# A change to a kernel

A Trainium2 kernel in raw Bass. Each change is traced through the code before it is run; then its result is given, and at the end why.

## The inputs

From the reference program:

~~~python
kernel_name = 'mk_decoder_preln_d1_seqx_r8_3d5442'
~~~

The reference program's inputs, by name, type and shape:

~~~text
x: float32 [4, 256, 256]
ctx_2048: float32 [4, 64, 256]
itok_BxS_0_1023: int32 [4, 256]
L0_attn_W: float32 [8, 256, 256]
L0_xattn_W_kvc: float32 [256, 64]
L0_xattn_W_dq: float32 [256, 96]
L0_xattn_W_uq: float32 [96, 2048]
L0_xattn_W_qr: float32 [96, 1024]
L0_xattn_W_uk: float32 [64, 2048]
L0_xattn_W_kr: float32 [64, 64]
L0_xattn_W_uv: float32 [64, 2048]
L0_xattn_W_o: float32 [2048, 256]
L0_ffn_w1: float32 [704, 256]
L0_ffn_w2: float32 [704, 256]
L0_ffn_w3: float32 [256, 704]
~~~

## The kernel

This version passes the check below. Parts that the changes do not touch are left out, as marked.

~~~python
from contextlib import ExitStack
import numpy as np
import concourse.bass as bass
from concourse import mybir
F32 = mybir.dt.float32
F16 = mybir.dt.float16
BF16 = mybir.dt.bfloat16
I32 = mybir.dt.int32
U32 = mybir.dt.uint32
ALU = mybir.AluOpType
ACT = mybir.ActivationFunctionType
AX = mybir.AxisListType
P = 128
B, S, D = 4, 256, 256
T = B * S
NT = T // P
G = 2
GROUPS = NT // G
KD = D // P
L = 8
LK = 64
H, HD, R = 16, 128, 64
QC, KVC = 96, 64
LOOKBACK = 8
F = 704
FJ = (F + P - 1) // P
NEG = -1e30
LN_EPS = 1e-5
Q_EPS = 1e-5
MAGIC_F16 = 1536.0
MAGIC = 1.5 * 2.0**23 + float(0x6600)
HALVED = 3
KEY_SLOTS = [s for s in range(1, 31) if s not in (13, 14, 15, 16)]
TOTALS = (slice(0, 1), slice(1, 4), slice(4, L))
def build(nc, x, w_attn, ident16, ident32, ctxT, seg, w_kvc, w_dq, w_ukqT, w_qr, w_uvT, w_kr, w_o, w12, w3, rope_q, rope_k,
          key_index, neg_eye, out):
    with ExitStack() as ctx:
        def sb(name, shape, dt):
            return ctx.enter_context(nc.sbuf_tensor(name, shape, dt))
        def ps(name, shape, dt):
            return ctx.enter_context(nc.psum_tensor(name, shape, dt))
        def sem(name):
            return ctx.enter_context(nc.semaphore(name))
        xs = sb("xs", [P, NT, D], F32)
        arena_a = sb("arena_a", [P, L * KD * D], F32)
        arena_o = sb("arena_o", [P, H * D], F32)
        arena_u = sb("arena_u", [P, 2 * H * HD], F32)
        stack_w_f32 = arena_a[:, :].rearrange("p (l c) -> p l c", l=L)
        rotary_q = [a[:, :].rearrange("p (n m s) -> p n m s", n=2, s=S) for a in (arena_a, arena_o)]
        wo = arena_o[:, :].rearrange("p (h d) -> p h d", h=H)
        hidden_parts0 = arena_o[:, 0:FJ * 512].bitcast(F16).rearrange("p (n j t) -> p n j t", n=2, j=FJ)
        probs = arena_u[:, 0:2 * H * LK].rearrange("p (n h k) -> p n h k", n=2, h=H)
        probs_T = arena_u[:, 2 * H * LK:4 * H * LK].rearrange("p (n c) -> p n c", n=2)
        arena_k = sb("arena_k", [P, KD * 2 * F + FJ * D], F32)
        wkvc = sb("wkvc", [P, KD, 2 * KVC], F32)
        wdq = sb("wdq", [P, KD, QC], F32)
        wqr = sb("wqr", [QC, H * R], F32)
        wkr = sb("wkr", [KVC, 2, 2 * R], F32)
        cos_sin_q = sb("cos_sin_q", [P, 2, S], F32)
        cos_sin_k = sb("cos_sin_k", [P, 4, LK], F32)
        key_middle = sb("key_middle", [P, 1], F32)
        neg_eye_sb = sb("neg_eye_sb", [P, 8 * LK], BF16)
        masked = sb("masked", [P, T], BF16)
        id32 = sb("id32", [P, P], F32)
        kvc = sb("kvc", [P, B * LK], F32)
        key_turns = sb("key_turns", [P, B, 2, LK], F32)
        absorbed_keys = sb("absorbed_keys", [QC, B, H, LK], F32)
        absorbed_values = sb("absorbed_values", [P, B, H // 2, D], F32)
        latent_qT = sb("latent_qT", [QC, T], F32)
        smax = sb("smax", [P, 2, H], F32)
        ssum = sb("ssum", [P, 2, H], F32)
        srec = sb("srec", [P, 2, H], F32)
        ff_sums = sb("ff_sums", [P, 4], F32)
        ff_scales = sb("ff_scales", [P, 4], F32)
        ff_upper = sb("ff_upper", [P, 4], F32)
        ff_lower = sb("ff_lower", [P, 4], F32)
        stack_w = sb("stack_w", [P, L, KD, D], F16)
        stack_below = sb("stack_below", [P, KD * D], F16)
        id16 = sb("id16", [P, P], F16)
        ones = sb("ones", [P, P], F32)
        stack_sums = sb("stack_sums", [P, L], F32)
        stack_scales = sb("stack_scales", [P, L], F32)
        stack_upper = sb("stack_upper", [P, L], F32)
        stack_lower = sb("stack_lower", [P, L], F32)
        stats = sb("stats", [P, NT, 6], F32)
        row_mean_var = sb("row_mean_var", [P, NT, 2], F32)
        rstd = sb("rstd", [P, NT], F32)
        row_var = sb("row_var", [P, NT], F32)
        row_std = sb("row_std", [P, NT], F32)
        normed = sb("normed", [P, NT, D], F32)
        stack_inverse = sb("stack_inverse", [P, L], F32)
        peak = sb("peak", [P, NT], F32)
        peak_floor = sb("peak_floor", [P, L + 1, NT], F32)
        floor_product = sb("floor_product", [P, NT], F32)
        peak_sum = sb("peak_sum", [P, NT], F32)
        peak_total = sb("peak_total", [P, NT], F32)
        round_factor = sb("round_factor", [P, NT], F32)
        floor_recip = sb("floor_recip", [P, NT], F32)
        product_scale = sb("product_scale", [P, NT], F32)
        above_magic = sb("above_magic", [P, NT, D], F32)
        w3_buffer = sb("w3_buffer", [P, FJ * D], F16)
        row_high = sb("row_high", [P, NT, D], F16)
        row_low = sb("row_low", [P, NT, D], F16)
        rows_T = sb("rows_T", [P, NT, 4 * P], F16)
        def part(arena, start, *dims):
            size = int(np.prod(dims))
            v = arena[:, start:start + size]
            if len(dims) == 2:
                v = v.rearrange("p (a b) -> p a b", a=dims[0])
            return v
        ukqT = part(arena_k, 0, H, KVC + QC)
        uvT = part(arena_k, H * (KVC + QC), H, KVC)
        ctx_T = part(arena_k, H * (2 * KVC + QC), KD, B * LK)
        absorbed_values_flat = absorbed_values[:, :, :, :].rearrange("p b m d -> p (b m d)")
# ... lines 115 to 120 left out
        ff_w3 = part(arena_k, KD * 2 * F, FJ, D)
        stack_w_flat = stack_w[:, :, :, :].rearrange("p l k d -> p (l k d)")
        ff_w12_ternary = part(stack_w_flat, 0, KD, 2 * F)
        ff_w3_ternary = part(w3_buffer, 0, FJ, D)
        ff_below = above_magic[:, :, :].rearrange("p i d -> p (i d)")[:, 0:FJ * D // 2].bitcast(F16)
        segs = row_high[:, :, :].rearrange("p i d -> p (i d)").bitcast(I32)
        seg_distance = row_low[:, :, :].rearrange("p i d -> p (i d)").bitcast(F32)
        above_halves = above_magic[:, :, :].rearrange("p i d -> p (i d)").bitcast(F16).rearrange("p (i d n) -> p i d n", i=NT, n=2)
        int_rows_T = rows_T[:, :, 0:KD * P]
        gate_sigmoid = part(arena_u, 0, 2, 512)
        hidden = part(arena_u, 1024, 2, 512)
        acc = ps("acc", [P, NT, D], F32)
        tp = ps("tp", [P, NT, 4 * P], F16)
        accf = acc[:, :, :].rearrange("p i d -> p (i d)").rearrange("p (b c) -> p b c", b=4)
        tpf = tp[:, :, :].rearrange("p i c -> p (i c)").bitcast(F32).rearrange("p (b c) -> p b c", b=4)
        def bank(n):
            return accf[:, n, :] if n < 4 else tpf[:, n - 4, :]
        x_in = [sem(f"x_in{g}") for g in range(GROUPS)]
        stack_w_in = [sem(f"stack_w_in{l}") for l in range(L)]
# ... lines 140 to 161 left out
        queriesT_done = sem("queriesT_done")
        queriesT_copied = sem("queriesT_copied")
        latent_done = sem("latent_done")
        latent_copied = sem("latent_copied")
        rotary_done = sem("rotary_done")
        rotary_turned = sem("rotary_turned")
        scores_done = sem("scores_done")
        scores_shifted = sem("scores_shifted")
        exp_done = sem("exp_done")
        recip_done = sem("recip_done")
        probs_done = sem("probs_done")
        probsT_done = sem("probsT_done")
        probsT_copied = sem("probsT_copied")
        attn_done = sem("attn_done")
        attn_added = sem("attn_added")
        ff_thresholds_ready = sem("ff_thresholds_ready")
        ff_sums_ready = sem("ff_sums_ready")
        ff_ternary_ready = sem("ff_ternary_ready")
        ff_totals_ready = sem("ff_totals_ready")
        ff_normed = sem("ff_normed")
        ff_high_ready = sem("ff_high_ready")
        ff_low_ready = sem("ff_low_ready")
        ffT_done = sem("ffT_done")
        ffT_copied = sem("ffT_copied")
        gate_done = sem("gate_done")
        sigmoid_done = sem("sigmoid_done")
        hidden_done = sem("hidden_done")
        hidden_high_done = sem("hidden_high_done")
        hidden_low_done = sem("hidden_low_done")
        result_done = sem("result_done")
        ones_set = sem("ones_set")
        rows_ready = sem("rows_ready")
        stack_sums_ready = sem("stack_sums_ready")
        stack_totals_ready = sem("stack_totals_ready")
        stack_below_ready = sem("stack_below_ready")
        stack_thresholds_ready = sem("stack_thresholds_ready")
        stack_ternary_ready = sem("stack_ternary_ready")
        first_var_ready = sem("first_var_ready")
        first_std_ready = sem("first_std_ready")
        step_done = sem("step_done")
        floors_set = sem("floors_set")
        first_normed = sem("first_normed")
        peaked = sem("peaked")
        totals_ready = sem("totals_ready")
        dequantised = [sem(f"dequantised{g}") for g in range(GROUPS)]
        high_ready = [sem(f"high_ready{g}") for g in range(GROUPS)]
        low_ready = [sem(f"low_ready{g}") for g in range(GROUPS)]
        sum_ready = sem("sum_ready")
        product_ready = sem("product_ready")
        floor_ready = sem("floor_ready")
        factor_ready = [sem(f"factor_ready{g}") for g in range(GROUPS)]
        rounded = [sem(f"rounded{g}") for g in range(GROUPS)]
        turned = [sem(f"turned{g}") for g in range(GROUPS)]
        turned_copied = [sem(f"turned_copied{g}") for g in range(GROUPS)]
        products_ready = [sem(f"products_ready{g}") for g in range(GROUPS)]
        SLOTS = L * GROUPS
        halved = range(GROUPS * HALVED, GROUPS * HALVED + GROUPS)
        half = lambda h: slice(LK * (h % 2), LK * (h % 2) + LK)
        query_rows_T = above_magic[:, :, :].rearrange("p i d -> p (i d)").rearrange("p (k t) -> p k t", k=KD)
        ff_rows_T = rows_T[:, :, :].rearrange("p i c -> p (i c)").rearrange("p (c t) -> p c t", c=2 * KD)
        hidden_parts = [hidden_parts0, arena_a[:, 0:FJ * 512].bitcast(F16).rearrange("p (n j t) -> p n j t", n=2, j=FJ)]
        SCALE = 1.0 / float(np.sqrt(np.float32(HD + R)))
        CH = 512
        NC = T // CH
        rows = lambda j: min(P, F - j * P)
        KEY_FACTORS, KEYS, VALUE_FACTORS, VALUES = 2, H // 4, H // 4, B * H // 4
        FIRST_KEYS = KEY_FACTORS
        FIRST_VALUE_FACTORS = FIRST_KEYS + KEYS
        FIRST_VALUES = FIRST_VALUE_FACTORS + VALUE_FACTORS
        KEY_STEPS = FIRST_VALUES + VALUES
        key_step_at = {s: n for n, s in enumerate(KEY_SLOTS)}
        def gate_bank(n, m):
            return bank(2 * ((n + 1) % 2) + m)
        def yt_bank(j):
            if j < 2:
                return accf[:, 0:1, :].bitcast(F16).rearrange("p b (i c) -> p (b i) c", i=2)
            return tp[:, 2 * (j - 2):2 * (j - 2) + 2, :]
        def rotary_bank(k):
            return bank((0, 1, 6, 7, 0, 1)[k] if k < 6 else 0)
        block = ctx.enter_context(nc.Block())
        @block.sync
        def _(sp):
            for g in range(GROUPS):
                sp.dma_start(xs[:, G * g:G * g + G, :], x.rearrange("(i p) d -> p i d", p=P)[:, G * g:G * g + G, :]).then_inc(x_in[g], 16)
            sp.dma_start(stack_w_f32[:, 0, :], w_attn[:, 0, :]).then_inc(stack_w_in[0], 16)
            for l in range(1, 4):
                sp.dma_start(stack_w_f32[:, l, :], w_attn[:, l, :]).then_inc(stack_w_in[l], 16)
            sp.dma_start(ukqT, w_ukqT).then_inc(ukq_in, 16)
            sp.dma_start(uvT, w_uvT).then_inc(uv_in, 16)
            for n in range(2):
                sp.dma_start(wo[:, H // 2 * n:H // 2 * (n + 1), :], w_o[:, H // 2 * n:H // 2 * (n + 1), :]).then_inc(w_o_in, 16)
            for l in range(4, L):
                sp.dma_start(stack_w_f32[:, l, :], w_attn[:, l, :]).then_inc(stack_w_in[l], 16)
            sp.wait_ge(key_step_done, FIRST_VALUES)
            sp.dma_start(ff_w12, w12).then_inc(ff_in, 16)
# ... lines 257 to 263 left out
        def _(act):
# ... lines 265 to 273 left out
            def sum_layer(l):
                act.wait_ge(stack_w_in[l], 16)
                nc.scalar.activation(stack_w[:, l].rearrange("p k d -> p (k d)"), stack_w_f32[:, l, :], ACT.Abs,
                                     accum_out=stack_sums[:, l:l + 1]).then_inc(stack_sums_ready, 1)
            def key_copy(n):
                act.wait_ge(key_step_done, n + 1)
                if n < FIRST_KEYS:
                    last = nc.scalar.copy(key_factors[:, 4 * n:4 * n + 4, :], bank(6 + n)[:, 0:4 * QC].rearrange("p (m c) -> p m c", m=4))
                elif n < FIRST_VALUE_FACTORS:
                    for e in range(2):
                        h = 4 * (n - FIRST_KEYS) + e
                        last = nc.scalar.copy(absorbed_keys[:, :, h:h + 3:2, :].rearrange("q b m k -> q m b k"),
                                              bank(6 + e)[0:QC, :].rearrange("q (m b k) -> q m b k", m=2, b=B))
                elif n < FIRST_VALUES:
                    j = n - FIRST_VALUE_FACTORS
                    last = nc.scalar.copy(value_factors[:, 2 * j:2 * j + 2, :], bank(6 + n % 2).rearrange("p (m d) -> p m d", m=2))
                else:
                    b, j = divmod(n - FIRST_VALUES, H // 4)
                    if b == B - 1 and j == 0:
                        act.wait_ge(krot_ready, 1)
                    last = nc.scalar.copy(absorbed_values[:, b, 2 * j:2 * j + 2, :], bank(6 + n % 2).rearrange("p (m d) -> p m d", m=2))
# ... lines 295 to 311 left out
            def round_group(q, g):
                act.wait_ge(factor_ready[g], q + 1)
                for i in range(G * g, G * g + G):
                    src = normed if q == 0 else acc
                    last = nc.scalar.activation(above_magic[:, i, :], src[:, i, :], ACT.Identity, scale=round_factor[:, i:i + 1],
                                                bias=MAGIC)
                last.then_inc(rounded[g], 1)
            def high_rows_group(g):
                act.wait_ge(dequantised[g], 1)
                for i in range(G * g, G * g + G):
                    last = nc.scalar.copy(row_high[:, i, :], above_magic[:, i, :])
                last.then_inc(high_ready[g], 1)
            def copy_halves(g):
                act.wait_ge(turned[g], HALVED + 1)
                nc.scalar.copy(rows_T[:, G * g:G * g + G, :].bitcast(U32),
                               tp[:, G * (g % 2):G * (g % 2) + G, :].bitcast(U32)).then_inc(turned_copied[g], 1)
            for s in range(SLOTS + 1):
# ... lines 329 to 334 left out
                if s < 3:
                    sum_layer(s + 1)
                elif 8 <= s < 12:
                    sum_layer(s - 4)
                if s - 1 in key_step_at:
                    key_copy(key_step_at[s - 1])
            def deviations(n):
                h = slice(NT // 2 * ((n - 1) % 2), NT // 2 * ((n - 1) % 2 + 1))
                act.wait_ge(later_var_ready, n)
                nc.scalar.activation(row_std[:, h], row_var[:, h], ACT.Sqrt).then_inc(later_std_ready, 1)
# ... lines 345 to 354 left out
            def exps(i):
                act.wait_ge(scores_shifted, i + 1)
                nc.scalar.activation(probs[:, i % 2], probs[:, i % 2], ACT.Exp, scale=SCALE).then_inc(exp_done, 1)
            def copy_probs(i):
                act.wait_ge(probsT_done, i + 1)
                nc.scalar.copy(probs_T[:, i % 2, :], tpf[:, 2:4, :].rearrange("p b c -> p (b c)")).then_inc(probsT_copied, 1)
            def high_rows(tiles):
                for i in tiles:
                    act.wait_ge(ff_normed, i + 1)
                    nc.scalar.copy(row_high[:, i, :], normed[:, i, :]).then_inc(ff_high_ready, 1)
            def copy_rows(j):
                act.wait_ge(ffT_done, j + 1)
                src = yt_bank(j)
                nc.scalar.copy(ff_rows_T[:, :, 2 * P * j:2 * P * (j + 1)].bitcast(U32).rearrange("p c (i t) -> p i c t", i=2),
                               src.bitcast(U32).rearrange("p i (c t) -> p i c t", c=2 * KD)).then_inc(ffT_copied, 1)
            exps(0)
            for i in range(NT):
# ... lines 372 to 374 left out
                if i == 3:
                    deviations(3)
                elif i == 4:
                    high_rows(range(0, 4))
                elif i == 5 or i == 6:
                    copy_rows(i - 5)
            for n in range(NC * FJ):
                c, j = divmod(n, FJ)
                r = slice(0, rows(j))
                if n == 0:
                    deviations(4)
                elif n == 2:
                    high_rows(range(4, 8))
                if n == 5:
# ... lines 389 to 393 left out
                nc.scalar.activation(gate_sigmoid[r, n % 2, :], gate_bank(n, 0)[r], ACT.Sigmoid, scale=1.0 / 2048).then_inc(sigmoid_done, 1)
                act.wait_ge(hidden_done, n + 1)
                nc.scalar.copy(hidden_parts[c][r, 0, j, :], hidden[r, n % 2, :]).then_inc(hidden_high_done, 1)
        @block.gpsimd
        def _(pool):
            nc.gpsimd.memset(ones[:], 1.0).then_inc(ones_set, 1)
            nc.gpsimd.memset(peak_floor[:, 0, :], Q_EPS / 127.0).then_inc(floors_set, 1)
            nc.gpsimd.memset(latent_blocks, 0.0).then_inc(blocks_zero, 1)
            pool.wait_ge(keyside_in, 64)
            pool.wait_ge(latent_kv_copied, 2)
            for n, (src, dst) in enumerate(((0, 0), (1, 1), (1, 2), (0, 3))):
                last = nc.gpsimd.tensor_tensor(rot_products[:, dst, :].rearrange("p (b k) -> p b k", b=B),
                                               raw_rot_keys[:, src, :].rearrange("p (b k) -> p b k", b=B),
                                               cos_sin_k[:, dst:dst + 1, :].to_broadcast([P, B, LK]), ALU.mult)
            last.then_inc(rot_in, 1)
            pool.wait_ge(rot_in, 1)
            for n in range(2):
                last = nc.gpsimd.tensor_tensor(key_turns[:, :, n, :],
                                               rot_products[:, 2 * n, :].rearrange("p (b k) -> p b k", b=B),
                                               rot_products[:, 2 * n + 1, :].rearrange("p (b k) -> p b k", b=B), ALU.add)
            last.then_inc(krot_ready, 1)
            pool.wait_ge(krot_ready, 1)
            def next_floor(q, g):
                s = slice(G * g, G * g + G)
                pool.wait_ge(factor_ready[g], q + 1)
                if q == HALVED:
                    pool.wait_ge(floor_ready, GROUPS * (q - 1) + g + 1)
                    scaled = peak_floor[:, q, s]
                else:
                    nc.gpsimd.tensor_tensor(floor_product[:, s], peak_floor[:, q, s], round_factor[:, s], ALU.mult).then_inc(product_ready, 1)
                    pool.wait_ge(product_ready, GROUPS * (q - (q > HALVED)) + g + 1)
                    scaled = floor_product[:, s]
                nc.gpsimd.tensor_tensor(peak_floor[:, q + 1, s], scaled, stack_inverse[:, q:q + 1].to_broadcast([P, G]),
                                        ALU.mult).then_inc(floor_ready, 1)
            pool.wait_ge(stack_thresholds_ready, 1)
            for s in range(SLOTS):
                if s in (GROUPS, 4 * GROUPS):
                    pool.wait_ge(stack_thresholds_ready, 2 if s == GROUPS else 3)
                next_floor(*divmod(s, GROUPS))
            def normalize(i):
                pool.wait_ge(recip_done, i + 1)
                nc.gpsimd.tensor_tensor(probs[:, i % 2], probs[:, i % 2], srec[:, i % 2, :].unsqueeze(2).to_broadcast([P, H, LK]),
                                        ALU.mult).then_inc(probs_done, 1)
            for i in range(NT):
                normalize(i)
        @block.vector
        def _(dve):
            done = [0]
            def link(ins):
                done[0] += 1
                ins.then_inc(step_done, 1)
                dve.wait_ge(step_done, done[0])
            for g in range(GROUPS):
                dve.wait_ge(x_in[g], 16)
                for i in range(G * g, G * g + G):
                    last = nc.vector.bn_stats(stats[:, i, :], xs[:, i, :])
            link(last)
            for i in range(NT):
                last = nc.vector.bn_aggr(row_mean_var[:, i, :], stats[:, i, :])
            link(last)
            nc.vector.tensor_scalar(row_var[:], row_mean_var[:, :, 1], LN_EPS, None, ALU.add).then_inc(first_var_ready, 1)
            dve.wait_ge(first_std_ready, 1)
            dve.wait_ge(first_var_ready, 1)
            link(nc.vector.reciprocal(rstd[:], row_std[:]))
            link(nc.vector.tensor_tensor(row_std[:], rstd[:], rstd[:], ALU.mult))
            link(nc.vector.tensor_tensor(row_std[:], row_std[:], row_var[:], ALU.mult))
            link(nc.vector.tensor_scalar(row_std[:], row_std[:], -0.5, 1.5, ALU.mult, ALU.add))
            link(nc.vector.tensor_tensor(rstd[:], rstd[:], row_std[:], ALU.mult))
            def thresholds(n):
                s = TOTALS[n]
                dve.wait_ge(stack_totals_ready, n + 1)
                link(nc.vector.tensor_scalar(stack_scales[:, s], (acc[:, 4 + 2 * n, s] if n < 2 else bank(7)[:, s]), 1.0 / (D * D), Q_EPS, ALU.mult, ALU.add))
                nc.vector.reciprocal(stack_inverse[:, s], stack_scales[:, s])
                nc.vector.tensor_scalar(stack_upper[:, s], stack_scales[:, s], 0.5, None, ALU.mult)
                nc.vector.tensor_scalar(stack_lower[:, s], stack_scales[:, s], -0.5, None, ALU.mult).then_inc(stack_thresholds_ready, 1)
                dve.wait_ge(stack_thresholds_ready, n + 1)
            def below_layer(l):
                if l > 0:
                    dve.wait_ge(stack_ternary_ready, l)
                nc.vector.tensor_scalar(stack_below[:], stack_w_f32[:, l, :], stack_lower[:, l:l + 1], None,
                                        ALU.is_lt).then_inc(stack_below_ready, 1)
            def ternary_layer(l):
                dve.wait_ge(stack_sums_ready, l + 1)
                dve.wait_ge(stack_below_ready, l + 1)
                nc.vector.scalar_tensor_tensor(stack_w[:, l].rearrange("p k d -> p (k d)"), stack_w_f32[:, l, :], stack_upper[:, l:l + 1],
                                               stack_below[:], ALU.is_gt, ALU.subtract).then_inc(stack_ternary_ready, 1)
            def first_rows(g):
                for i in range(G * g, G * g + G):
                    last = nc.vector.tensor_scalar(normed[:, i, :], xs[:, i, :], row_mean_var[:, i, 0:1], rstd[:, i:i + 1],
                                                   ALU.subtract, ALU.mult)
                last.then_inc(first_normed, 1)
                dve.wait_ge(first_normed, g + 1)
            def peaks(q, g):
                s = slice(G * g, G * g + G)
                if q > 0:
                    dve.wait_ge(products_ready[g], q)
                nc.vector.tensor_reduce(peak[:, s], (normed if q == 0 else acc)[:, s, :], axis=AX.X, op=ALU.max,
                                        apply_absolute_value=True).then_inc(peaked, 1)
            def denominators(q, g):
# ... lines 493 to 503 left out
                dve.wait_ge(totals_ready, g + 1)
                nc.vector.tensor_scalar(peak_sum[:, s], peak_total[:, s], 1.0 / 127.0, None, ALU.mult).then_inc(sum_ready, 1)
            def factors(q, g):
                s = slice(G * g, G * g + G)
                dve.wait_ge(sum_ready, GROUPS * q + g + 1)
                nc.vector.reciprocal(round_factor[:, s], peak_sum[:, s]).then_inc(factor_ready[g], 1)
            def copy_group(q, g):
                dve.wait_ge(turned[g], q + 1)
                nc.vector.tensor_scalar(int_rows_T[:, G * g:G * g + G, :], tp[:, G * (g % 2):G * (g % 2) + G, 0:KD * P], MAGIC_F16, None,
                                        ALU.subtract).then_inc(turned_copied[g], 1)
            def dequantise(g):
                dve.wait_ge(rounded[g], HALVED + 1)
                for i in range(G * g, G * g + G):
                    last = nc.vector.tensor_scalar(above_magic[:, i, :], above_magic[:, i, :], MAGIC, peak_sum[:, i:i + 1], ALU.subtract,
                                                   ALU.mult)
                last.then_inc(dequantised[g], 1)
            def low_rows_group(g):
                dve.wait_ge(high_ready[g], 1)
                for i in range(G * g, G * g + G):
                    last = nc.vector.tensor_tensor(row_low[:, i, :], above_magic[:, i, :], row_high[:, i, :], ALU.subtract)
                last.then_inc(low_ready[g], 1)
            dve.wait_ge(floors_set, 1)
            for s in range(SLOTS + 2):
                q, g = divmod(s, GROUPS)
                if s < GROUPS:
                    first_rows(g)
                if s < SLOTS:
                    peaks(q, g)
                if s >= 2 and s - 2 not in halved:
                    copy_group(*divmod(s - 2, GROUPS))
                if s < SLOTS:
                    denominators(q, g)
                    factors(q, g)
                if s - 1 in halved:
                    dequantise((s - 1) % GROUPS)
                if s - 2 in halved:
                    low_rows_group((s - 2) % GROUPS)
                if s == 0:
                    thresholds(0)
                    below_layer(0)
                    ternary_layer(0)
                elif s == 4:
                    thresholds(1)
                    below_layer(1)
                    ternary_layer(1)
                elif q + 1 < L and g == 1 and q > 0:
                    if q + 1 == TOTALS[2].start:
                        thresholds(2)
                    below_layer(q + 1)
                elif q + 1 < L and g == 2 and q > 0:
                    ternary_layer(q + 1)
                if s == 7:
                    dve.wait_ge(dist_ready, 1)
                    nc.vector.tensor_scalar(masked[:], seg_distance, float(LOOKBACK) / 2, None, ALU.is_gt).then_inc(mask_ready, 1)
            dve.wait_ge(floor_ready, SLOTS)
            link(nc.vector.reciprocal(floor_recip[:], peak_floor[:, L, :]))
            link(nc.vector.tensor_scalar(product_scale[:], floor_recip[:], Q_EPS / 127.0, None, ALU.mult))
            def row_statistics(tiles):
                for i in tiles:
                    last = nc.vector.bn_stats(stats[:, i, :], xs[:, i, :])
                link(last)
                for i in tiles:
                    last = nc.vector.bn_aggr(row_mean_var[:, i, :], stats[:, i, :])
                link(last)
            def variances(h):
                nc.vector.tensor_scalar(row_var[:, h], row_mean_var[:, h, 1], LN_EPS, None, ALU.add).then_inc(later_var_ready, 1)
            def norm_scales(h, n, times):
                dve.wait_ge(later_std_ready, n)
                dve.wait_ge(later_var_ready, n)
                link(nc.vector.reciprocal(rstd[:, h], row_std[:, h]))
                link(nc.vector.tensor_tensor(row_std[:, h], rstd[:, h], rstd[:, h], ALU.mult))
                link(nc.vector.tensor_tensor(row_std[:, h], row_std[:, h], row_var[:, h], ALU.mult))
                link(nc.vector.tensor_scalar(row_std[:, h], row_std[:, h], -0.5 * times, 1.5 * times, ALU.mult, ALU.add))
                link(nc.vector.tensor_tensor(rstd[:, h], rstd[:, h], row_std[:, h], ALU.mult))
            def normalized(tiles, ready):
                for i in tiles:
                    nc.vector.tensor_scalar(normed[:, i, :], xs[:, i, :], row_mean_var[:, i, 0:1], rstd[:, i:i + 1],
                                            ALU.subtract, ALU.mult).then_inc(ready, 1)
            halves = [slice(0, NT // 2), slice(NT // 2, NT)]
            def add_stack(h):
                for i in range(NT)[h]:
                    if i % G == 0:
                        dve.wait_ge(products_ready[i // G], L)
                    last = nc.vector.scalar_tensor_tensor(xs[:, i, :], acc[:, i, :], product_scale[:, i:i + 1], xs[:, i, :],
                                                          ALU.mult, ALU.add)
                link(last)
# ... lines 590 to 599 left out
            def feed_forward_sums(n):
                if n == 0:
                    dve.wait_ge(ff_in, 48)
                    link(nc.vector.memset(ff_sums[:], 0.0))
                if n < 2:
                    nc.vector.tensor_reduce(ff_sums[:, n:n + 1], ff_w12[:, :, F * n:F * n + F], axis=AX.XY, op=ALU.add,
                                            apply_absolute_value=True)
                else:
                    nc.vector.tensor_reduce(ff_sums[:, 2:3], ff_w3[:, 0:FJ - 1, :], axis=AX.XY, op=ALU.add,
                                            apply_absolute_value=True)
                    nc.vector.tensor_reduce(ff_sums[0:rows(FJ - 1), 3:4], ff_w3[0:rows(FJ - 1), FJ - 1, :], axis=AX.X,
                                            op=ALU.add, apply_absolute_value=True).then_inc(ff_sums_ready, 1)
            def turn(k):
                b, n = divmod(k, 4)
                dve.wait_ge(rotary_done, k + 1)
                for c in range(2):
                    last = nc.vector.tensor_tensor(rotary_q[b % 2][:, c, 2 * n:2 * n + 2, :],
                                                   rotary_bank(k).rearrange("p (m s) -> p m s", m=2),
                                                   cos_sin_q[:, c:c + 1, :].to_broadcast([P, 2, S]), ALU.mult)
                last.then_inc(rotary_turned, 1)
            def less_max(i):
                src = (accf[:, 2:4, :] if i % 2 == 0 else tpf[:, 0:2, :]).rearrange("p b (h k) -> p (b h) k", k=LK)
                dve.wait_ge(scores_done, i + 1)
                if i >= 2:
                    dve.wait_ge(probsT_done, i - 1)
                link(nc.vector.tensor_reduce(smax[:, i % 2, :], src, axis=AX.X, op=ALU.max))
                nc.vector.tensor_tensor(probs[:, i % 2], src, smax[:, i % 2, :].unsqueeze(2).to_broadcast([P, H, LK]),
                                        ALU.subtract).then_inc(scores_shifted, 1)
            def sums(i):
                dve.wait_ge(exp_done, i + 1)
                link(nc.vector.tensor_reduce(ssum[:, i % 2, :], probs[:, i % 2], axis=AX.X, op=ALU.add))
                nc.vector.reciprocal(srec[:, i % 2, :], ssum[:, i % 2, :]).then_inc(recip_done, 1)
            def add_attn(i):
                dve.wait_ge(attn_done, i + 1)
                nc.vector.tensor_tensor(xs[:, i, :], bank(1)[:, 0:D], xs[:, i, :], ALU.add).then_inc(attn_added, 1)
            def feed_forward_thresholds():
                dve.wait_ge(ff_totals_ready, 1)
                link(nc.vector.tensor_scalar(ff_scales[:, 0:2], bank(0)[:, 0:2], 1.0 / (F * D), 1e-8, ALU.mult, ALU.add))
                link(nc.vector.tensor_reduce(ff_sums[:, 0:1], bank(0)[:, 2:4], axis=AX.X, op=ALU.add))
                link(nc.vector.tensor_scalar(ff_scales[:, 2:3], ff_sums[:, 0:1], 1.0 / (F * D), 1e-8, ALU.mult, ALU.add))
                nc.vector.tensor_scalar(ff_upper[:, 0:3], ff_scales[:, 0:3], 0.5, None, ALU.mult)
                nc.vector.tensor_scalar(ff_lower[:, 0:3], ff_scales[:, 0:3], -0.5, None, ALU.mult).then_inc(ff_thresholds_ready, 1)
                dve.wait_ge(ff_thresholds_ready, 1)
            def low_rows(tiles):
                for i in tiles:
                    dve.wait_ge(ff_high_ready, i + 1)
                    nc.vector.tensor_tensor(row_low[:, i, :], normed[:, i, :], row_high[:, i, :], ALU.subtract).then_inc(ff_low_ready, 1)
            def ternary(n):
                if n < 2 * KD:
                    k, m = divmod(n, 2)
                    w, o, th = ff_w12[:, k, F * m:F * m + F], ff_w12_ternary[:, k, F * m:F * m + F], m
                    tmp = ff_below[:, 0:F]
                elif n == 2 * KD:
                    w, o, th = ff_w3[:, 0:FJ - 1, :], ff_w3_ternary[:, 0:FJ - 1, :], 2
                    tmp = ff_below[:, 0:(FJ - 1) * D].rearrange("p (j d) -> p j d", j=FJ - 1)
                else:
                    r = slice(0, rows(FJ - 1))
                    w, o, th = ff_w3[r, FJ - 1, :], ff_w3_ternary[r, FJ - 1, :], 2
                    tmp = ff_below[r, 0:D]
                q = slice(0, w.shape[0])
                link(nc.vector.tensor_scalar(tmp, w, ff_lower[q, th:th + 1], None, ALU.is_lt))
                nc.vector.scalar_tensor_tensor(o, w, ff_upper[q, th:th + 1], tmp, ALU.is_gt, ALU.subtract).then_inc(ff_ternary_ready, 1)
                dve.wait_ge(ff_ternary_ready, n + 1)
            dve.wait_ge(queryside_in, 80)
# ... lines 664 to 668 left out
            for i in range(NT):
# ... lines 670 to 677 left out
                if i == 4:
                    norm_scales(halves[0], 3, 2048.0)
                    normalized(range(NT)[halves[0]], ff_normed)
                elif i == 5:
                    feed_forward_thresholds()
                    low_rows(range(NT)[halves[0]])
                    ternary(0)
                    ternary(1)
                elif i == 6:
                    ternary(2)
                    ternary(3)
                add_attn(i)
                if i < 3:
                    feed_forward_sums(i)
                elif i == 3:
                    dve.wait_ge(attn_added, 4)
                    row_statistics(range(NT)[halves[0]])
# ... lines 695 to 698 left out
            def low(n):
                c, j = divmod(n, FJ)
                r = slice(0, rows(j))
                dve.wait_ge(hidden_high_done, n + 1)
                nc.vector.tensor_tensor(hidden_parts[c][r, 1, j, :], hidden[r, n % 2, :], hidden_parts[c][r, 0, j, :],
                                        ALU.subtract).then_inc(hidden_low_done, 1)
            for n in range(NC * FJ):
                c, j = divmod(n, FJ)
# ... lines 707 to 712 left out
                if n in (6, 8):
                    ternary(4 if n == 6 else 5)
                dve.wait_ge(sigmoid_done, n + 1)
                if n >= 2:
# ... lines 717 to 728 left out
        def _(pe):
# ... lines 730 to 738 left out
            def weight_totals(n):
                s = TOTALS[n]
                pe.wait_ge(stack_sums_ready, s.stop)
                if n == 2:
                    pe.wait_ge(key_step_copied, KEY_SLOTS.index(17))
                nc.tensor.matmul(acc[:, 4 + 2 * n, s] if n < 2 else bank(7)[:, s], ones[:], stack_sums[:, s], start=True,
                                 stop=True).then_inc(stack_totals_ready, 1)
            weight_totals(0)
            pe.wait_ge(id_in, 16)
            def turn_group(q, g):
                s = GROUPS * q + g
                if s >= 2:
                    pe.wait_ge(turned_copied[(g - 2) % GROUPS], (s - 2) // GROUPS + 1)
                if q == HALVED:
                    pe.wait_ge(low_ready[g], 1)
                    for j in range(G):
                        for n, half_of in enumerate((row_low, row_high)):
                            for k in range(KD):
                                c = (k * 2 + n) * P
                                last = nc.tensor.transpose(tp[:, G * (g % 2) + j, c:c + P], half_of[:, G * g + j, k * P:(k + 1) * P],
                                                           id16[:])
                    last.then_inc(turned[g], 1)
                    return
                pe.wait_ge(rounded[g], q + 1)
                for j in range(G):
                    for k in range(KD):
                        last = nc.tensor.transpose(tp[:, G * (g % 2) + j, k * P:(k + 1) * P],
                                                   above_halves[:, G * g + j, k * P:(k + 1) * P, 0], id16[:])
                last.then_inc(turned[g], 1)
            def multiply_group(q, g):
                pe.wait_ge(turned_copied[g], q + 1)
                if g == 0:
                    pe.wait_ge(stack_ternary_ready, q + 1)
                if q == 0 and g >= 2:
                    pe.wait_ge(stack_thresholds_ready, g - 1)
                parts = 2 if q == HALVED else 1
                for i in range(G * g, G * g + G):
                    for n in range(parts * KD):
                        last = nc.tensor.matmul(acc[:, i, :], rows_T[:, i, n * P:(n + 1) * P], stack_w[:, q, n // parts, :], start=n == 0,
                                                stop=n == parts * KD - 1)
                last.then_inc(products_ready[g], 1)
            def key_step(n):
                if n == KEY_SLOTS.index(17):
                    pe.wait_ge(stack_thresholds_ready, 3)
                if n < FIRST_KEYS:
                    pe.wait_ge(latent_kv_copied, 2)
                    pe.wait_ge(ukq_in, 16)
                    for m in range(4):
                        for e in range(2):
                            h = 2 * (4 * n + m) + e
                            last = nc.tensor.matmul(bank(6 + n)[half(e), QC * m:QC * (m + 1)], ukqT[:, h, 0:KVC], ukqT[:, h, KVC:],
                                                    start=True, stop=True)
                elif n < FIRST_VALUE_FACTORS:
                    pe.wait_ge(key_step_copied, n)
                    for m in range(2):
                        for e in range(2):
                            last = nc.tensor.matmul(bank(6 + e)[0:QC, B * LK * m:B * LK * (m + 1)],
                                                    key_factors[half(e), 2 * (n - FIRST_KEYS) + m, :], kvc[half(e), :], start=True, stop=True)
                elif n < FIRST_VALUES:
                    j = n - FIRST_VALUE_FACTORS
                    pe.wait_ge(key_step_copied, n if j == 0 else n - 1)
                    if j == 0:
                        pe.wait_ge(uv_in, 16)
                        pe.wait_ge(w_o_in, 32)
                    for m in range(2):
                        for e in range(2):
                            h = 2 * (2 * j + m) + e
                            last = nc.tensor.matmul(bank(6 + n % 2)[half(e), D * m:D * (m + 1)], uvT[:, h, :], wo[:, h, :],
                                                    start=True, stop=True)
                else:
                    b, j = divmod(n - FIRST_VALUES, H // 4)
                    pe.wait_ge(key_step_copied, n if n == FIRST_VALUES else n - 1)
                    if n == FIRST_VALUES:
                        pe.wait_ge(blocks_ready, 1)
                    for m in range(2):
                        last = nc.tensor.matmul(bank(6 + n % 2)[:, D * m:D * (m + 1)], latent_blocks[:, b, :], value_factors[:, 2 * j + m, :],
                                                start=True, stop=True)
                last.then_inc(key_step_done, 1)
            for s in range(SLOTS + 2):
                if s - 3 in halved:
                    multiply_group(*divmod(s - 3, GROUPS))
                if s >= 2 and s - 2 not in halved:
                    multiply_group(*divmod(s - 2, GROUPS))
                if s - 2 in halved:
                    turn_group(*divmod(s - 2, GROUPS))
                if 1 <= s <= SLOTS and s - 1 not in halved:
                    turn_group(*divmod(s - 1, GROUPS))
                if s in (3, 13):
                    weight_totals(1 if s == 3 else 2)
                if s in key_step_at:
                    key_step(key_step_at[s])
            pe.wait_ge(queryside_in, 80)
            def turn_rows(c):
                for i in range(4 * c, 4 * c + 4):
                    pe.wait_ge(queries_normed, i + 1)
                    for k in range(KD):
                        o = (i % 2 * KD + k) * P
                        last = nc.tensor.transpose(bank(i // 2)[:, o:o + P], normed[:, i, k * P:(k + 1) * P], id32[:])
                    if i % 2:
                        last.then_inc(queriesT_done, 1)
            def latent_queries(c):
                pe.wait_ge(queriesT_copied, 2 * c + 2)
                for k in range(KD):
                    last = nc.tensor.matmul(bank(4 + c)[0:QC, :], wdq[:, k, :], query_rows_T[:, k, 512 * c:512 * (c + 1)],
                                            start=k == 0, stop=k == KD - 1)
                last.then_inc(latent_done, 1)
            def rotary(k):
                b, n = divmod(k, 4)
                free = 0 if k < 4 else k - 3 if k < 6 else k - 1 if k == 6 else k
                if free > 0:
                    pe.wait_ge(rotary_turned, free)
                for e in range(2):
                    m = 2 * n + e
                    last = nc.tensor.matmul(rotary_bank(k)[:, S * e:S * (e + 1)], wqr[:, 2 * R * m:2 * R * (m + 1)],
                                            latent_qT[:, S * b:S * (b + 1)], start=True, stop=True)
                last.then_inc(rotary_done, 1)
            def scores(i):
                b = i // 2
                tok = slice(P * i, P * (i + 1))
                pos = slice(P * (i % 2), P * (i % 2 + 1))
                pe.wait_ge(rotary_turned, 4 * b + 4)
                if i >= 2:
                    pe.wait_ge(scores_shifted, i - 1)
# ... lines 862 to 867 left out
                for r in range(H // 2):
                    for n in range(2):
                        for m in range(2):
                            last = nc.tensor.matmul(dst[m][:, LK * r:LK * (r + 1)], rotary_q[b % 2][half(m), n, r, pos],
                                                    key_turns[half(m), b, n, :], start=False, stop=n == 1 and r == H // 2 - 1)
                last.then_inc(scores_done, 1)
            def turn_norms(j):
                for i in (2 * j, 2 * j + 1):
                    pe.wait_ge(ff_low_ready, i + 1)
                    for n, half_of in enumerate((row_high, row_low)):
                        for k in range(KD):
                            o = (n * KD + k) * P
                            last = nc.tensor.transpose(yt_bank(j)[:, i % 2, o:o + P], half_of[:, i, k * P:(k + 1) * P],
                                                       id16[:])
                last.then_inc(ffT_done, 1)
            def gate_products(n):
                c, j = divmod(n, FJ)
                if n == 0:
                    pe.wait_ge(ff_ternary_ready, 2 * KD)
                elif n == 1:
                    pe.wait_ge(attn_added, NT)
                pe.wait_ge(ffT_copied, NT // 4 * (c + 1))
# ... lines 890 to 898 left out
            def turn_probs(i):
                pe.wait_ge(probs_done, i + 1)
                if i >= 1:
                    pe.wait_ge(probsT_copied, i)
                for m in range(H // 2):
                    last = nc.tensor.transpose(bank(6 + m // 4)[:, m % 4 * P:(m % 4 + 1) * P],
                                               probs[:, i % 2, 2 * m:2 * m + 2, :].rearrange("p h k -> p (h k)"), id32[:])
                last.then_inc(probsT_done, 1)
            def values(i):
                pe.wait_ge(probsT_copied, i + 1)
                if i >= 1:
                    pe.wait_ge(attn_added, i)
                for m in range(H // 2):
                    last = nc.tensor.matmul(bank(1)[:, 0:D], probs_T[:, i % 2, P * m:P * (m + 1)], absorbed_values[:, i // 2, m, :],
                                            start=m == 0, stop=m == H // 2 - 1)
                last.then_inc(attn_done, 1)
# ... lines 915 to 928 left out
            for i in range(NT):
# ... lines 930 to 935 left out
                if i == 6:
                    pe.wait_ge(ff_thresholds_ready, 1)
                    turn_norms(0)
                elif i == 7:
                    pe.wait_ge(ffT_copied, 1)
                    turn_norms(1)
# ... lines 942 to 952 left out
            for i in range(NT):
# ... lines 954 to 958 left out
                for j in range(FJ):
                    r = slice(0, rows(j))
                    for n in range(2):
                        last = nc.tensor.matmul(tpf[:, i // 2, (i % 2) * D:(i % 2) * D + D], hidden_parts[c][r, n, j, t],
                                                ff_w3_ternary[r, j, :], start=j == 0 and n == 0, stop=j == FJ - 1 and n == 1)
                last.then_inc(result_done, 1)
def kernel(**inputs):
# ... lines 966 to 970 left out
    def even_odd(v):
        return v.reshape(*v.shape[:-1], D // KD, KD).swapaxes(-1, -2).reshape(v.shape)
# ... lines 973 to 976 left out
    freq = (1.0 / 10000.0 ** (np.arange(R // 2, dtype=np.float32) / (R // 2))).astype(np.float32)
    angle = np.arange(S, dtype=np.float32)[None, :] * freq[:, None]
    cos, sin = np.cos(angle), np.sin(angle)
    ck, sk = cos[:, :LK], sin[:, :LK]
    arrays = {
# ... lines 982 to 987 left out
        "w_kvc": np.tile(a["L0_xattn_W_kvc"].reshape(KD, P, KVC).transpose(1, 0, 2), (1, 1, 2)),
# ... lines 989 to 996 left out
        "rope_q": np.stack([np.tile(cos, (4, 1)), np.tile(sin, (4, 1))], axis=1),
        "rope_k": np.stack([np.tile(np.concatenate([u, v]), (2, 1)) for u, v in ((ck, ck), (-sk, sk), (ck, -ck), (sk, sk))],
                           axis=1),
        "key_index": -np.tile(np.arange(LK, dtype=np.float32), 2)[:, None] - LOOKBACK / 2,
        "neg_eye": np.tile(NEG * np.eye(LK), (2, 8)).astype(ml_dtypes.bfloat16),
    }
    arrays = {k: np.ascontiguousarray(v) for k, v in arrays.items()}
    aps = {k: nc.dram_tensor(k, v.shape, mybir.dt.from_np(v.dtype), kind="ExternalInput").ap() for k, v in arrays.items()}
    out = nc.dram_tensor("out", (T, D), F32, kind="ExternalOutput").ap()
# ... lines 1006 to 1009 left out
~~~

## The check

Each version is built for the chip and then run in the instruction-level simulator with its race detector on. The run must end, and the outputs must be finite and agree with the reference within bounds. A version can fail by a data race, a semaphore race, a deadlock, NaN or inf, wrong values, a read of memory that it has not written, or a refusal by the build. The simulator fills memory that was never written with NaN and refuses most reads of bytes that still belong to an earlier tile.

## Change 1, to the kernel above

~~~diff
--- before.py
+++ after.py
@@ -76,6 +76,8 @@
         ff_lower = sb("ff_lower", [P, 4], F32)
         stack_w = sb("stack_w", [P, L, KD, D], F16)
         stack_below = sb("stack_below", [P, KD * D], F16)
+        pool_below = sb("pool_below", [P, KD * D], F16)
+        pool_above = sb("pool_above", [P, KD * D], F16)
         id16 = sb("id16", [P, P], F16)
         ones = sb("ones", [P, P], F32)
         stack_sums = sb("stack_sums", [P, L], F32)
@@ -194,6 +196,8 @@
         stack_sums_ready = sem("stack_sums_ready")
         stack_totals_ready = sem("stack_totals_ready")
         stack_below_ready = sem("stack_below_ready")
+        pool_below_ready = sem("pool_below_ready")
+        pool_above_ready = sem("pool_above_ready")
         stack_thresholds_ready = sem("stack_thresholds_ready")
         stack_ternary_ready = sem("stack_ternary_ready")
         first_var_ready = sem("first_var_ready")
@@ -426,10 +430,27 @@
                 nc.gpsimd.tensor_tensor(peak_floor[:, q + 1, s], scaled, stack_inverse[:, q:q + 1].to_broadcast([P, G]),
                                         ALU.mult).then_inc(floor_ready, 1)
             pool.wait_ge(stack_thresholds_ready, 1)
+            def ternary_part(l, n):
+                if n == 0:
+                    pool.wait_ge(stack_ternary_ready, l)
+                    nc.gpsimd.tensor_scalar(pool_below[:], stack_w_f32[:, l, :], stack_lower[:, l:l + 1], None, ALU.is_lt).then_inc(pool_below_ready, 1)
+                elif n == 1:
+                    pool.wait_ge(stack_ternary_ready, l)
+                    nc.gpsimd.tensor_scalar(pool_above[:], stack_w_f32[:, l, :], stack_upper[:, l:l + 1], None, ALU.is_gt).then_inc(pool_above_ready, 1)
+                else:
+                    pool.wait_ge(pool_below_ready, l - 1)
+                    pool.wait_ge(pool_above_ready, l - 1)
+                    pool.wait_ge(stack_sums_ready, l + 1)
+                    nc.gpsimd.tensor_tensor(stack_w[:, l].rearrange("p k d -> p (k d)"), pool_above[:], pool_below[:],
+                                            ALU.subtract).then_inc(stack_ternary_ready, 1)
             for s in range(SLOTS):
                 if s in (GROUPS, 4 * GROUPS):
                     pool.wait_ge(stack_thresholds_ready, 2 if s == GROUPS else 3)
                 next_floor(*divmod(s, GROUPS))
+                if s >= GROUPS and s // GROUPS + 1 < L and s % GROUPS < 3:
+                    if s == TOTALS[2].start * GROUPS - GROUPS:
+                        pool.wait_ge(stack_thresholds_ready, 3)
+                    ternary_part(s // GROUPS + 1, s % GROUPS)
             def normalize(i):
                 pool.wait_ge(recip_done, i + 1)
                 nc.gpsimd.tensor_tensor(probs[:, i % 2], probs[:, i % 2], srec[:, i % 2, :].unsqueeze(2).to_broadcast([P, H, LK]),
@@ -546,12 +567,8 @@
                     thresholds(1)
                     below_layer(1)
                     ternary_layer(1)
-                elif q + 1 < L and g == 1 and q > 0:
-                    if q + 1 == TOTALS[2].start:
-                        thresholds(2)
-                    below_layer(q + 1)
-                elif q + 1 < L and g == 2 and q > 0:
-                    ternary_layer(q + 1)
+                elif g == 1 and q + 1 == TOTALS[2].start:
+                    thresholds(2)
                 if s == 7:
                     dve.wait_ge(dist_ready, 1)
                     nc.vector.tensor_scalar(masked[:], seg_distance, float(LOOKBACK) / 2, None, ALU.is_gt).then_inc(mask_ready, 1)
@@ -823,7 +840,7 @@
                     turn_group(*divmod(s - 2, GROUPS))
                 if 1 <= s <= SLOTS and s - 1 not in halved:
                     turn_group(*divmod(s - 1, GROUPS))
-                if s in (3, 13):
+                if s in (3, 11):
                     weight_totals(1 if s == 3 else 2)
                 if s in key_step_at:
                     key_step(key_step_at[s])
~~~

### Trace

1. The diff, hunk by hunk.
 - SBUF: `pool_below` and `pool_above`, each `[P, KD * D]` F16.
 - Semaphores `pool_below_ready` and `pool_above_ready`.
 - Pool: `ternary_part(l, n)`, which reads `stack_w_f32`, `stack_lower` and `stack_upper`, writes the two new buffers and `stack_w[:, l]`, and increments `stack_ternary_ready`. It is called in the floor loop, with one extra wait on `stack_thresholds_ready`.
 - Vector: `below_layer` and `ternary_layer` for layers 2 to 7 removed; `thresholds(2)` kept in its own branch.
 - PE: `weight_totals(2)` moves from s = 13 to s = 11. It touches bank 7, `stack_sums_ready`, `key_step_copied` and `stack_totals_ready`.

2. Space and operands. The two buffers add 2 * 512 * 2 = 2048 bytes per partition. The large printed tensors come to about 192,000 bytes before the change, so about 194,100 after it, against roughly 208 KiB (212,992) usable. Pool's operands are all in SBUF: F32 weights, `[P, 1]` F32 scalars, F16 outputs. None is in PSUM, which the Trainium skill says GpSimd cannot touch. Elementwise work there is described as slow, not forbidden. No refusal appears on the printed lines.

3. Pool loop by hand, with GROUPS = 4 and SLOTS = 32. At s = 4 the call is `ternary_part(2, 0)`, at s = 5 `ternary_part(2, 1)`, at s = 6 `ternary_part(2, 2)`. At s = 12 it is `ternary_part(4, 0)`, where `TOTALS[2].start * GROUPS - GROUPS` = 12 gives the wait for thresholds 3. The last layer is at s = 24, 25, 26 with l = 7; s = 28 gives l = 8 and is skipped. Layers 2 to 7 are therefore each built once.
 Are layer 2's thresholds written first? Pool waits `stack_thresholds_ready` 2 at s = 4, and `thresholds(1)` covers columns 1:4 with its increment on the last write. The weights are ordered as well: that count follows `stack_totals_ready`, which follows `stack_sums_ready`, which follows `act.wait_ge(stack_w_in[l], 16)`. Layers 4 to 7 get the same chain through count 3.

4. Does one Pool instruction read what another left unfinished, or overwrite bytes still being read? The subtraction for l = 2 waits for both new semaphores at 1; for l = 7 it waits for 6, which is the sixth increment. Reuse of `pool_below` and `pool_above` for l = 3 follows `pool.wait_ge(stack_ternary_ready, l)`, that is 3, reached only when the layer 2 subtraction completes. Overwriting the Abs results in `stack_w[:, l]` follows `stack_sums_ready` at l + 1. All three orders are held by explicit waits.

5. `stack_ternary_ready` now has two producers. Vector makes increments 1 and 2 (s = 0 and s = 4). Pool waits for 2 before its first work on layer 2, so its increment is always the third, and later ones are serial. PE's `pe.wait_ge(stack_ternary_ready, q + 1)` keeps its meaning, layer q complete. No ambiguous count arises there.

6. The removed Vector branch. `ternary_layer(1)` waits `stack_below_ready` 2, and `below_layer(0)` and `below_layer(1)` remain as the two increments. `thresholds(2)` still runs: g == 1 and q + 1 == 4 give s = 13, after the s == 0 and s == 4 branches fail. It waits for `stack_totals_ready` 3, so it depends on the moved PE call.

7. The moved call. `weight_totals(2)` executes
 `pe.wait_ge(stack_sums_ready, s.stop)` with 8, then
 `pe.wait_ge(key_step_copied, KEY_SLOTS.index(17))`.
 The first: ACT calls `sum_layer(s - 4)` for s = 8 to 11, giving layers 4 to 7, so 8 is the total of all eight layers.
 The second: `KEY_SLOTS` keeps 1 to 12, drops 13 to 16, then resumes at 17. Slots 1 to 12 occupy indices 0 to 11, so `KEY_SLOTS.index(17)` = 12. PE therefore needs twelve key copies.

8. Can twelve copies exist when PE is at s = 11? Within a PE slot the order is multiply, turn, `weight_totals`, then `if s in key_step_at: key_step(key_step_at[s])`. `key_step_at[11]` = 10 and `key_step_at[12]` = 11. On reaching `weight_totals(2)` at s = 11, PE has issued key steps 0 to 9 only, since slot 10 issued step 9. `key_step_done` can thus reach at most 10.
 ACT's `key_copy(n)` begins `act.wait_ge(key_step_done, n + 1)`. Copy 10 needs 11, and copy 11 needs 12. Steps 10 and 11 stand behind the PE wait on the same in-order stream.

9. Could `key_step_copied` rise by more than one per copy? Its increment is in a left-out line. The printed users fix the count: step n at FIRST_KEYS onward waits `pe.wait_ge(key_step_copied, n)`, meaning copies 0 to n - 1 of the shared banks are out. At s = 13 of the earlier code, a wait for 12 comes exactly after step 11 at s = 12, which agrees with one increment per copy. With that count, at s = 11 the semaphore stops at 10 and the wait for 12 is never met.

10. Consequences elsewhere. PE stops at s = 11, so `stack_totals_ready` never becomes 3. ACT stops at copy 10, waiting for `key_step_done` 11. Vector soon lacks further `turned` and `products_ready` increments or stops in `thresholds(2)`, and Pool stops on `factor_ready` or thresholds 3. No engine has another source for the missing key steps: `key_step` is called only from the PE slot loop. The cycle is PE wait, copy 11, step 11, PE wait.

11. Weighing. The Pool work itself is ordered: its riskiest access, the write of `stack_w[:, l]`, is closed by the two new semaphores plus `stack_sums_ready` and by `stack_ternary_ready` toward PE. The early `weight_totals(2)` asks for twelve copies two key steps before PE can produce them, on every schedule. No earlier fault was found, so the forecast is a deadlock.

Verdict before the run: it deadlocks (chance of passing: 3 in 100).

### Result

The version deadlocked.

~~~text
DeadlockException: Deadlock detected!
simulate(): machine quiescent with 22 timeline(s) still parked — deadlock:
  core 0 I-1618: parked on SemWait { wait: SyncWait { sync_type: semaphore, id: 127, ant_name: Some("key_step_copied"), wait_mode: sem_ge_imm, wait_value: Some(12), wait_reg: None }, receive_overhead_ns: 29 }
  core 0 I-191: parked on SemWait { wait: SyncWait { sync_type: semaphore, id: 126, ant_name: Some("key_step_done"), wait_mode: sem_ge_imm, wait_value: Some(11), wait_reg: None }, receive_overhead_ns: 8 }
[cut]
~~~

## Trying a fix

Steps 7 and 8 found it: I-1618's `key_step_copied` 12 is the wait in `weight_totals(2)` at s = 11, I-191's `key_step_done` 11 is copy 10's. The message is cut. The call must follow the key step of s = 12, so s = 13 is its first place.

~~~diff
--- before.py
+++ after.py
@@ -841,5 +841,5 @@
                 if 1 <= s <= SLOTS and s - 1 not in halved:
                     turn_group(*divmod(s - 1, GROUPS))
-                if s in (3, 11):
+                if s in (3, 13):
                     weight_totals(1 if s == 3 else 2)
                 if s in key_step_at:
~~~

At s = 13 PE has issued key steps 0 to 11, so twelve copies can come. Vector issues `copy_group` and `factors` before `thresholds(2)`, so PE and ACT can advance. Pool, held at its s = 12 for thresholds 3, has already made 13 `floor_ready` increments; Vector likely needs 10 at s = 13. The remaining risk is a race that the deadlock hid, perhaps over a buffer laid out in a left-out line. The printed waits order Pool's reads and writes, so a pass is likely. Chance of passing: 92 in 100.

The patched version passed the check.

The pass confirms that the call at s = 13 cures the fault in the simulator. The patch gives up the earlier totals and keeps the Pool build. "`s = 13` is its first place" is too strict: after `key_step` in slot 12 the printed PE order would serve too, untested. That Vector needs 10 `floor_ready` increments there was a guess at left-out lines.

## Why change 1 failed

The deciding rule comes from the code: the increments that a wait needs must not depend, directly or through another engine, on work queued behind it on the same engine. Before the change, slot 12 had already issued step 11 when PE reached `weight_totals(2)`. A chip would hang as well: the Trainium skill's page on debugging hangs lists unsatisfiable semaphore waits as a cause. No chip run is shown.

The trace in hindsight. The forecast was right, by the right cause; steps 7 and 8 decided it. Step 9 is false in "step n at FIRST_KEYS onward waits `pe.wait_ge(key_step_copied, n)`": steps 2 to 6 and 10 wait for n, but 7 to 9 and 11 onward wait for `n - 1`. One increment per copy still fits these waits, though the increment itself is in left-out lines and was inferred. The patched version keeps the Pool code of steps 3 to 5, and its pass found no race there in the simulator; for the chip it settles nothing.

To carry over. When a block that waits on a semaphore is moved earlier in an engine's loop, count the increments that can exist at its new place, and leave out those that need, directly or through another engine, work still queued behind it on that engine.
